# A change to a kernel

A Trainium2 kernel in Tile for eight cores. Each change is traced through the code before it is run; then its result is given, and at the end why.

## The inputs

From the reference program:

~~~python
kernel_name = 'mk_seq_postln_d1_jaxref_r8_c4c50a'
~~~

The reference program's inputs, by name, type and shape, before any split over the cores:

~~~text
L0_attn_x: bfloat16 [2, 1024, 256]
L0_attn_w_aq: bfloat16 [4, 4, 256, 128]
L0_attn_w_ak: bfloat16 [4, 256, 128]
L0_attn_w_av: bfloat16 [4, 256, 128]
L0_attn_w_ao: bfloat16 [4, 4, 128, 256]
L0_ffn_gate_w: bfloat16 [256, 64]
L0_ffn_bias: bfloat16 [64]
L0_ffn_w_gate: bfloat16 [64, 256, 96]
L0_ffn_w_up: bfloat16 [64, 256, 96]
L0_ffn_w_down: bfloat16 [64, 96, 256]
L0_ffn_ws_gate: bfloat16 [256, 96]
L0_ffn_ws_up: bfloat16 [256, 96]
L0_ffn_ws_down: bfloat16 [96, 256]
~~~

## The kernel

This version passes the check below.

~~~python
from contextlib import ExitStack
import numpy as np
import ml_dtypes
from concourse import mybir, bass
from concourse.kernels.custom_comms import mesh
F32 = mybir.dt.float32
F16 = mybir.dt.float16
BF = mybir.dt.bfloat16
A = mybir.AluOpType
AF = mybir.ActivationFunctionType
AX = mybir.AxisListType
G8 = [list(range(8))]
ET = mybir.EngineType
SCALE = float(128.0 ** -0.5)
def input_shard_spec():
    all3 = ("core_a", "core_b", "hbm")
    grp = ("core_b", "hbm")
    return {
        "L0_attn_x": ("core_a", None, None),
        "L0_attn_w_aq": (grp, None, None, None),
        "L0_attn_w_ak": (grp, None, None),
        "L0_attn_w_av": (grp, None, None),
        "L0_attn_w_ao": (grp, None, None, None),
        "L0_ffn_w_gate": (all3, None, None),
        "L0_ffn_w_up": (all3, None, None),
        "L0_ffn_w_down": (all3, None, None),
    }
def _bc(ap, d, n):
    shp = list(ap.shape)
    shp[d] = n
    return ap.broadcast_to(shp)
def _constants():
    bf = ml_dtypes.bfloat16
    pos = np.arange(1024, dtype=np.float32)[:, None]
    fr = np.power(np.float32(10000.0), -np.arange(64, dtype=np.float32) / np.float32(64))[None, :]
    ang = (pos * fr.astype(np.float32)).astype(np.float32)
    cos = np.cos(ang).astype(np.float32).T
    sin = np.sin(ang).astype(np.float32).T
    c = {}
    cs = np.stack([np.concatenate([cos, cos], 0), np.concatenate([-sin, sin], 0)], 1)
    c["cs0"] = np.ascontiguousarray(cs[:, :, 0:256]).reshape(128, 512)
    c["cs1"] = np.ascontiguousarray(cs[:, :, 256:512]).reshape(128, 512)
    c["cs2"] = np.ascontiguousarray(cs[:, :, 512:768]).reshape(128, 512)
    c["cs3"] = np.ascontiguousarray(cs[:, :, 768:1024]).reshape(128, 512)
    kk, rr_, ii = np.arange(128)[:, None, None], np.arange(8)[None, :, None], np.arange(16)[None, None, :]
    c["mask"] = np.tile(np.where(kk > ii * 8 + rr_, np.float32(-1e30), np.float32(0)).reshape(128, 128), (1, 4)).astype(bf)
    c["idf"] = np.eye(128, dtype=np.float32)
    c["idb"] = np.concatenate([np.eye(128), 0.25 * np.eye(128)], 1).astype(bf)
    k = np.arange(128)[:, None]
    m = np.arange(128)[None, :]
    c["tri"] = np.concatenate([k < m, k == m, np.ones((128, 128), bool)], 1).astype(np.float16)
    c["iota"] = np.tile(np.tile(np.arange(48) - 2047, 8)[None, :], (128, 1)).astype(np.float16)
    r = np.arange(8)
    p = np.arange(128)
    own = np.arange(2)[None, :, None] * 1024 + p[None, None, :] * 8 + r[:, None, None]
    c["own"] = np.tile(own.reshape(8, 1, 256), (1, 128, 1)).astype(np.float16)
    tid = np.arange(2)[None, None, :] * 1024 + p[:, None, None] * 8 + r[None, :, None]
    c["tid"] = tid.reshape(128, 16).astype(np.float16)
    sl = np.arange(3)[None, :] * 128 + p[:, None]
    c["sel8"] = (sl[:, :, None] // 48 == np.arange(8)).astype(np.float32).reshape(128, 24)
    return c
def _segments():
    out, j = [], 0
    for c in range(3):
        for e in range(8):
            a, b = max(e * 48, c * 128), min(e * 48 + 48, c * 128 + 128)
            if a < b:
                out.append((c, j, e, a - c * 128, b - a, a))
                j += 1
    return out
def _moe(tc, nc, sb, wk, outs, d):
    idh, hz = d["idh"], d["hz"]
    rr, gw, biasf, mhalf, idb, idf, tri, iota, tid, sel8, own = (d[k] for k in "rr gw biasf mhalf idb idf tri iota tid sel8 own".split())
    wsg, wsu, wsd, weg, weu, wed = (d[k] for k in "wsg wsu wsd weg weu wed".split())
    V, G, S, T = nc.vector, nc.gpsimd, nc.scalar, nc.tensor
    with tc.sbuf_pool(name="mo", bufs=1) as mo, tc.psum_pool(name="ps2", bufs=1) as ps, ExitStack() as es:
        es.enter_context(tc.manual_schedule(engines={ET.PE, ET.DVE, ET.Activation}))
        def psT(name, shape=(128, 512), dt=F32):
            return ps.tile(list(shape), dt, name=name, tag="T", bufs=2)
        def psG(name, shape=(128, 512), dt=F32):
            return ps.tile(list(shape), dt, name=name, tag="G", bufs=3)
        def psY(name, shape=(128, 512), dt=F32):
            return ps.tile(list(shape), dt, name=name, tag="Y", bufs=2)
        wps = ps.tile([128, 512], F32, name="wps")
        idr = idb
        def warm(n):
            for _ in range(n):
                T.matmul(wps[:], idr, wed_w, start=True, stop=True)
        wed_w = weg[:].rearrange("p e k f -> p (e k f)")[:, 0:512]
        z = sb.tile([128, 2, 256], F32, name="z")
        za = sb.tile([128, 2, 256], F32, name="za")
        zb = sb.tile([128, 256], F32, name="zb")
        V.tensor_tensor(out=za[:, 0, :], in0=rr[:, 0, :], in1=rr[:, 1, :], op=A.add)
        G.tensor_tensor(out=zb[:], in0=rr[:, 6, :], in1=rr[:, 7, :], op=A.add)
        V.tensor_tensor(out=za[:, 1, :], in0=rr[:, 4, :], in1=rr[:, 5, :], op=A.add)
        V.tensor_tensor(out=z[:, 0, :], in0=rr[:, 2, :], in1=rr[:, 3, :], op=A.add)
        V.tensor_tensor(out=z[:, 0, :], in0=z[:, 0, :], in1=za[:, 0, :], op=A.add)
        def stats(zt, b, tag):
            st = wk.tile([128, nc.vector.BN_STATS_DIM], F32, name="st")
            mv = sb.tile([128, nc.vector.BN_AGGR_DIM], F32, name="mv" + tag)
            ve = wk.tile([128, 1], F32, name="ve")
            rstd = sb.tile([128, 1], F32, name="rstd" + tag)
            V.bn_stats(out=st[:], in_=zt)
            V.bn_aggr(out=mv[:], in_=st[:])
            V.tensor_scalar(out=ve[:], in0=mv[:, 1:2], scalar1=1e-5, scalar2=None, op0=A.add)
            G.tensor_tensor(out=rstd[:], in0=ve[:], in1=mhalf[:, 0:1], op=A.pow)
            return mv, rstd
        zT = sb.tile([128, 2, 2, 128], F32, name="zT")
        warm(12)
        mvs = [stats(z[:, 0, :], 0, "a0")]
        V.tensor_tensor(out=z[:, 1, :], in0=zb[:], in1=za[:, 1, :], op=A.add)
        mvs.append(stats(z[:, 1, :], 1, "a1"))
        for b in range(2):
            pt = psT("zt", (128, 256))
            for k in range(2):
                T.transpose(pt[:, k * 128:(k + 1) * 128], z[:, b, k * 128:(k + 1) * 128], idf[:])
            S.copy(out=zT[:, b, :, :].rearrange("p k t -> p (k t)"), in_=pt[:])
        lgs = []
        for b in range(2):
            lg = psY("lg")
            for k in range(2):
                T.matmul(lg[:, 0:64], zT[:, b, k, :], gw[:, k, :], start=(k == 0), stop=(k == 1))
            lgs.append(lg)
        warm(14)
        sc = sb.tile([128, 2, 64], F32, name="sc")
        for b in range(2):
            S.activation(out=sc[:, b, :], in_=lgs[b][:, 0:64], func=AF.Sigmoid, scale=mvs[b][1][:])
        sil = wk.tile([128, 1], F32, name="sil")
        S.activation(out=sil[:], in_=mhalf[:, 0:1], func=AF.Silu)
        x1h = sb.tile([128, 2, 256], F16, name="x1h")
        for b in range(2):
            V.tensor_scalar(out=x1h[:, b, :], in0=z[:, b, :], scalar1=mvs[b][0][:, 0:1], scalar2=mvs[b][1][:], op0=A.subtract, op1=A.mult)
        xaw = mo.tile([128, 8, 2, 265], F16, name="xaw")
        mesh.tile_mesh_allgather_device(tc, xaw[:, :, :, 0:256], x1h[:], "R p b m -> S p R b m", replica_groups=G8, stream="x")
        sbt = sb.tile([128, 2, 64], F32, name="sbt")
        g8 = sb.tile([128, 16, 8], F32, name="g8")
        sbg = sbt[:].rearrange("p b (g e) -> p (b g) e", g=8)
        for b in range(2):
            V.tensor_tensor(out=sbt[:, b, :], in0=sc[:, b, :], in1=biasf[:], op=A.add)
        for g in range(16):
            V.max(out=g8[:, g, :], in_=sbg[:, g, :])
        gs = sb.tile([128, 2, 8], F32, name="gs")
        V.tensor_tensor(out=gs[:].rearrange("p b g -> p (b g)").unsqueeze(2), in0=g8[:, :, 0:1], in1=g8[:, :, 1:2], op=A.add)
        gm = sb.tile([128, 2, 8], F32, name="gm")
        for b in range(2):
            V.max(out=gm[:, b, :], in_=gs[:, b, :])
        pen = sb.tile([128, 2, 8], F32, name="pen")
        V.tensor_tensor(out=pen[:], in0=gs[:], in1=_bc(gm[:, :, 3:4], 2, 8), op=A.is_lt)
        tmp = sb.tile([128, 2, 64], F32, name="tmp")
        V.scalar_tensor_tensor(out=tmp[:].rearrange("p b (g e) -> p (b g) e", g=8), in0=_bc(pen[:].rearrange("p b g -> p (b g)").unsqueeze(2), 2, 8), scalar=-1e30, in1=sbg, op0=A.mult, op1=A.add)
        tm = sb.tile([128, 2, 8], F32, name="tm")
        for b in range(2):
            V.max(out=tm[:, b, :], in_=tmp[:, b, :])
        sel = sb.tile([128, 8, 2, 8], F16, name="sel")
        V.tensor_tensor(out=sel[:].rearrange("p s b e -> p b s e"), in0=tmp[:].rearrange("p b (s e) -> p b s e", s=8), in1=_bc(_bc(tm[:, :, 5:6], 2, 8).unsqueeze(3), 3, 8), op=A.is_ge)
        sa = mo.tile([128, 8, 16], F16, name="sa")
        mesh.tile_mesh_alltoall_device(tc, sa[:], sel[:].rearrange("p s b e -> p s (b e)"), replica_groups=G8)
        wsl = sb.tile([128, 2, 64], F32, name="wsl")
        V.tensor_tensor(out=wsl[:].rearrange("p b (s e) -> p b s e", s=8), in0=sc[:].rearrange("p b (s e) -> p b s e", s=8), in1=sel[:].rearrange("p s b e -> p b s e"), op=A.mult)
        wsum = sb.tile([128, 2], F32, name="wsum")
        V.tensor_reduce(out=wsum[:].unsqueeze(2), in_=wsl[:], axis=AX.X, op=A.add)
        V.reciprocal(out=wsum[:], in_=wsum[:])
        wn = sb.tile([128, 8, 2, 8], F16, name="wn")
        for b in range(2):
            V.tensor_scalar(out=wn[:, :, b, :], in0=wsl[:, b, :].rearrange("p (s e) -> p s e", s=8), scalar1=wsum[:, b:b + 1], scalar2=2.5, op0=A.mult, op1=A.mult)
        wa = mo.tile([128, 8, 16], F16, name="wa")
        mesh.tile_mesh_alltoall_device(tc, wa[:], wn[:].rearrange("p s b e -> p s (b e)"), replica_groups=G8, stream="w")
        x1T = sb.tile([128, 2, 256], F16, name="x1T")
        pt = psG("x1t", (128, 2, 256), F16)
        for k in range(2):
            for b in range(2):
                T.transpose(pt[:, k, b * 128:(b + 1) * 128], x1h[:, b, k * 128:(k + 1) * 128], idh[:])
        S.copy(out=x1T[:], in_=pt[:])
        pg = psG("pg")
        pu = psG("pu")
        for k in range(2):
            T.matmul(pg[0:96, 0:256], wsg[:, k, :], x1T[:, k, :], start=(k == 0), stop=(k == 1))
        for k in range(2):
            T.matmul(pu[0:96, 0:256], wsu[:, k, :], x1T[:, k, :], start=(k == 0), stop=(k == 1))
        warm(8)
        gsh = sb.tile([96, 256], F32, name="gsh")
        hs = sb.tile([96, 256], BF, name="hs")
        S.activation(out=gsh[:], in_=pg[0:96, 0:256], func=AF.Silu)
        V.tensor_tensor(out=hs[:], in0=pu[0:96, 0:256], in1=gsh[:], op=A.mult)
        L3, I1, ON = (tri[:, i * 128:(i + 1) * 128] for i in range(3))
        pp = psT("pp", (128, 8, 16))
        for k in range(8):
            T.matmul(pp[:, k:8, :], I1, sa[:, 0:8 - k, :], start=(k == 0), stop=False, skip_group_check=True)
        tot = sb.tile([128, 16], F16, name="tot")
        with nc.allow_low_precision("counts up to 8 are exact in fp16"):
            V.tensor_reduce(out=tot[:].unsqueeze(2), in_=sa[:].rearrange("p r f -> p f r"), axis=AX.X, op=A.add)
        T.matmul(pp[:], L3, _bc(tot[:].unsqueeze(1), 1, 8), start=False, stop=False, skip_group_check=True)
        T.matmul(pp[:, :, 8:16], ON, _bc(tot[:, 0:8].unsqueeze(1), 1, 8), start=False, stop=True, skip_group_check=True)
        posm = sb.tile([128, 128, 2], F16, name="posm")
        V.scalar_tensor_tensor(out=posm[:], in0=_bc(sa[:].rearrange("p r f -> p (r f)").unsqueeze(2), 2, 2), scalar=-2048.0, in1=_bc(pp[:].rearrange("p r f -> p (r f)").unsqueeze(2), 2, 2), op0=A.mult, op1=A.add)
        G.tensor_copy(out=xaw[:, :, :, 264:265].rearrange("p r b o -> p (r b) o"), in_=tid[:].unsqueeze(2))
        G.tensor_copy(out=xaw[:, :, :, 256:264], in_=wa[:].rearrange("p r (b e) -> p r b e", b=2))
        gp = [psG("gp%d" % c) for c in range(3)]
        iov = iota[:].rearrange("p (e s o) -> p e s o", e=8, o=2)
        for a in range(16):
            selm = mo.tile([128, 8, 24, 2], F16, name="selm", bufs=4)
            V.tensor_tensor(out=selm[:], in0=_bc(posm[:, a * 8:a * 8 + 8, :].unsqueeze(2), 2, 24), in1=iov, op=A.is_equal)
            sf = selm[:].rearrange("p e s o -> p (e s o)")
            for c in range(3):
                T.matmul(gp[c][:, 0:265], sf[:, c * 128:(c + 1) * 128], xaw[:, a // 2, a % 2, :], start=(a == 0), stop=(a == 15))
        xg = sb.tile([128, 3, 256], F16, name="xg")
        S.copy(out=xg[:, 0, :], in_=gp[0][:, 0:256])
        V.tensor_copy(xg[:, 1, :], gp[1][:, 0:256])
        S.copy(out=xg[:, 2, :], in_=gp[2][:, 0:256])
        tslot = sb.tile([128, 3], F16, name="tslot")
        wm = sb.tile([128, 3, 8], F32, name="wm")
        wslot = sb.tile([128, 3], F32, name="wslot")
        for c in range(3):
            V.tensor_copy(tslot[:, c:c + 1], gp[c][:, 264:265])
        ta = mo.tile([128, 8, 3], F16, name="ta")
        mesh.tile_mesh_allgather_device(tc, ta[:], tslot[:], "R p f -> S p R f", replica_groups=G8, stream="w")
        xgT = sb.tile([128, 3, 2, 128], F16, name="xgT")
        for c in range(3):
            pt = psT("xgt", (128, 2, 128), F16)
            for k in range(2):
                T.transpose(pt[:, k, :], xg[:, c, k * 128:(k + 1) * 128], idh[:])
            if c == 1:
                V.tensor_copy(xgT[:, c], pt[:])
            else:
                S.copy(out=xgT[:, c], in_=pt[:])
        for c in range(3):
            V.tensor_tensor(out=wm[:, c, :], in0=gp[c][:, 256:264], in1=sel8[:, c * 8:c * 8 + 8], op=A.mult)
        V.tensor_reduce(out=wslot[:].unsqueeze(2), in_=wm[:], axis=AX.X, op=A.add)
        taf = sb.tile([128, 24], F32, name="taf")
        ct = mo.tile([128, 3, 8, 256], BF, name="ct")
        def mk_ct(c, rs_):
            for r in rs_:
                V.tensor_scalar(out=ct[:, c, r, :], in0=own[:], scalar1=taf[:, r * 3 + c:r * 3 + c + 1], scalar2=None, op0=A.is_equal)
        pg, pu = psY("peg"), psY("peu")
        ge = sb.tile([96, 384], F32, name="ge")
        do = sb.tile([128, 3, 256], BF, name="do")
        da = mo.tile([128, 3, 8, 256], BF, name="da")
        def up(c):
            for (_, j, e, col, w, s0) in [x for x in _segments() if x[0] == c]:
                for wt, p in ((weg, pg), (weu, pu)):
                    for k in range(2):
                        T.matmul(p[0:96, s0:s0 + w], wt[:, e, k, :], xgT[:, c, k, col:col + w], start=(k == 0), stop=(k == 1))
            cs_ = slice(c * 128, c * 128 + 128)
            S.activation(out=ge[:, cs_], in_=pg[0:96, cs_], func=AF.Silu)
            for (_, j, e, col, w, s0) in [x for x in _segments() if x[0] == c]:
                V.tensor_tensor(out=hz[:, j, col:col + w], in0=pu[0:96, s0:s0 + w], in1=ge[:, s0:s0 + w], op=A.mult)
        def down(c):
            pd = psG("pd")
            sg = [x for x in _segments() if x[0] == c]
            for i, (_, j, e, col, w, s0) in enumerate(sg):
                T.matmul(pd[:, 0:256], hz[:, j, :], wed[:, e, :], start=(i == 0), stop=(i == len(sg) - 1))
            S.activation(out=do[:, c, :], in_=pd[:, 0:256], func=AF.Copy, scale=wslot[:, c:c + 1])
            mesh.tile_mesh_allgather_device(tc, da[:, c], do[:, c, :], "R p f -> S p R f", replica_groups=G8, stream="d%d" % c)
        up(0)
        up(1)
        down(0)
        up(2)
        down(1)
        V.tensor_copy(taf[:], ta[:].rearrange("p r c -> p (r c)"))
        mk_ct(0, range(8))
        down(2)
        mk_ct(1, range(8))
        mk_ct(2, range(8))
        warm(6)
        yp = [psY("y0"), psY("y1")]
        for b in range(2):
            T.matmul(yp[b][:, 0:256], hs[:, b * 128:(b + 1) * 128], wsd[:], start=True, stop=False)
            T.matmul(yp[b][:, 0:256], idh[:], x1h[:, b, :], start=False, stop=False)
        fin = sb.tile([128, 2, 256], BF, name="fin")
        fa = mo.tile([128, 2, 8, 256], BF, name="fa")
        ov = outs[0].rearrange("b (p r) m -> b p (r m)", r=8)
        for c in range(3):
            for b in range(2):
                for r in range(8):
                    T.matmul(yp[b][:, 0:256], ct[:, c, r, b * 128:(b + 1) * 128], da[:, c, r, :], start=False, stop=(c == 2 and r == 7))
        st2 = [stats(yp[b][:, 0:256], b, "b%d" % b) for b in range(2)]
        for b in range(2):
            mv, rstd = st2[b]
            V.tensor_scalar(out=fin[:, b, :], in0=yp[b][:, 0:256], scalar1=mv[:, 0:1], scalar2=rstd[:], op0=A.subtract, op1=A.mult)
            mesh.tile_mesh_allgather_device(tc, fa[:, b], fin[:, b, :], "R p f -> S p R f", replica_groups=G8, stream="d%d" % b)
            fv = fa[:, b].rearrange("p r m -> p (r m)")
            nc.sync.dma_start(out=ov[b, 0:64], in_=fv[0:64])
            nc.scalar.dma_start(out=ov[b, 64:128], in_=fv[64:128])
def kernel(tc, ins, outs):
    nc = tc.nc
    cd = {k: nc.inline_tensor(v, name="kc_" + k) for k, v in _constants().items()}
    x_in = ins["L0_attn_x"]
    wq_in, wk_in, wv_in, wo_in = (ins["L0_attn_w_" + s] for s in ("aq", "ak", "av", "ao"))
    with tc.sbuf_pool(name="sb", bufs=1) as sb, tc.sbuf_pool(name="wk", bufs=2) as wk, ExitStack() as att:
        at = att.enter_context(tc.sbuf_pool(name="at", bufs=1))
        ps = att.enter_context(tc.psum_pool(name="ps", bufs=1))
        def const(name, dt, eng, pool=None):
            tl = (pool or sb).tile([128, cd[name].shape[1]], dt, name="c_" + name)
            eng.dma_start(out=tl[:], in_=cd[name][:, :])
            return tl
        xn = at.tile([128, 8, 256], BF, name="xn")
        xv = x_in.rearrange("b (t p) m -> p (b t) m", p=128)
        wk_s = at.tile([128, 2, 128], BF, name="wk_s")
        wkr_s = at.tile([128, 2, 128], BF, name="wkr_s")
        wv_s = at.tile([128, 2, 128], BF, name="wv_s")
        wq_s = at.tile([128, 4, 2, 128], BF, name="wq_s")
        wqr_s = at.tile([128, 4, 2, 128], BF, name="wqr_s")
        pre = sb.tile([128, 1], F32, name="pre")
        nc.sync.dma_start(out=xn[:, 0:2, :], in_=xv[:, 0:2, :])
        idb2 = const("idb", BF, nc.scalar)
        idb, idq = idb2[:, 0:128], idb2[:, 128:256]
        nc.sync.dma_start(out=wk_s[:], in_=wk_in.rearrange("g (p k) d -> p (g k) d", k=2))
        cs = [const("cs0", F32, nc.scalar, at)]
        nc.sync.dma_start(out=wq_s[:], in_=wq_in.rearrange("g h (p k) d -> p (g h) k d", k=2))
        nc.sync.dma_start(out=wv_s[:], in_=wv_in.rearrange("g (p k) d -> p (g k) d", k=2))
        nc.sync.dma_start(out=xn[:, 2:4, :], in_=xv[:, 2:4, :])
        cs.append(const("cs1", F32, nc.sync, at))
        nc.sync.dma_start(out=xn[:, 4:8, :], in_=xv[:, 4:8, :])
        cs.append(const("cs2", F32, nc.sync, at))
        cs.append(const("cs3", F32, nc.sync, at))
        mask = const("mask", BF, nc.sync, at)
        idf = const("idf", F32, nc.sync)
        wo_s = at.tile([128, 4, 256], BF, name="wo_s")
        nc.sync.dma_start(out=wo_s[:], in_=wo_in.rearrange("g h d m -> d (g h) m"))
        gw_b = sb.tile([128, 2, 64], BF, name="gw_b")
        nc.sync.dma_start(out=gw_b[:], in_=ins["L0_ffn_gate_w"].rearrange("(k p) e -> p k e", p=128))
        bias_b = sb.tile([128, 64], BF, name="bias_b")
        nc.sync.dma_start(out=bias_b[:], in_=_bc(ins["L0_ffn_bias"][:].unsqueeze(0), 0, 128))
        tri = const("tri", F16, nc.sync)
        iota = const("iota", F16, nc.sync)
        tid = const("tid", F16, nc.sync)
        sel8 = const("sel8", F32, nc.sync)
        pid = nc.sync.partition_id()
        own = sb.tile([128, 256], F16, name="own")
        nc.sync.dma_start(out=own[:], in_=cd["own"][bass.ds(pid, 1), :, :].rearrange("r p f -> (r p) f"))
        wsg = sb.tile([128, 2, 96], BF, name="wsg")
        wsu = sb.tile([128, 2, 96], BF, name="wsu")
        wsd = sb.tile([96, 256], BF, name="wsd")
        nc.sync.dma_start(out=wsg[:], in_=ins["L0_ffn_ws_gate"].rearrange("(k p) f -> p k f", p=128))
        nc.sync.dma_start(out=wsu[:], in_=ins["L0_ffn_ws_up"].rearrange("(k p) f -> p k f", p=128))
        nc.sync.dma_start(out=wsd[:], in_=ins["L0_ffn_ws_down"][:, :])
        weg = sb.tile([128, 8, 2, 96], BF, name="weg")
        weu = sb.tile([128, 8, 2, 96], BF, name="weu")
        wed = sb.tile([96, 8, 256], BF, name="wed")
        nc.sync.dma_start(out=weg[:], in_=ins["L0_ffn_w_gate"].rearrange("e (k p) f -> p e k f", p=128))
        nc.sync.dma_start(out=weu[:], in_=ins["L0_ffn_w_up"].rearrange("e (k p) f -> p e k f", p=128))
        nc.sync.dma_start(out=wed[:], in_=ins["L0_ffn_w_down"].rearrange("e f m -> f e m"))
        gw = sb.tile([128, 2, 64], F32, name="gw")
        biasf = sb.tile([128, 64], F32, name="biasf")
        onem = sb.tile([128, 128], F32, name="onem")
        mhalf = sb.tile([128, 2], F32, name="mhalf")
        idh = sb.tile([128, 128], F16, name="idh")
        hz = sb.tile([96, 10, 128], BF, name="hz")
        rcs = sb.tile([128, 8, 4], F32, name="rcs")
        rs = sb.tile([128, 8, 256], F32, name="rs")
        rr = sb.tile([128, 8, 256], F32, name="rr")
        def psS(name, shape=(128, 512), dt=F32):
            return ps.tile(list(shape), dt, name=name, tag="S", bufs=4)
        def psT(name, shape=(128, 512), dt=F32):
            return ps.tile(list(shape), dt, name=name, tag="T", bufs=2)
        xT = at.tile([128, 2, 1024], BF, name="xT")
        xTp = at.tile([128, 2, 1024], BF, name="xTp")
        kh = at.tile([128, 8, 128], F16, name="kh")
        kl = at.tile([128, 8, 128], F16, name="kl")
        qh = at.tile([128, 8, 4, 128], F16, name="qh")
        ql = at.tile([128, 8, 4, 128], F16, name="ql")
        vv = at.tile([128, 8, 257], F16, name="vv")
        later = []
        ROPE_LAG = [1]
        def defer(n, f):
            later.append([n, f])
        wsrc = at.tile([128, 512], BF, name="wsrc")
        def warm(n):
            def f():
                w = psT("warm")
                for _ in range(n):
                    nc.tensor.matmul(w[:], wsrc[:, 0:128], wsrc[:], start=True, stop=True)
            return f
        def u_const():
            nc.vector.memset(wsrc[:], 0.0)
            nc.vector.memset(pre[:], 0.0)
            nc.vector.memset(vv[:, :, 128:129], 1.0)
            nc.scalar.activation(out=pre[:], in_=pre[:], func=AF.Exp)
            for j in range(10):
                nc.gpsimd.memset(hz[:, j, :], 0.0)
            nc.gpsimd.memset(mhalf[:], -0.5)
            nc.gpsimd.tensor_copy(out=wkr_s[:, :, 0:64], in_=wk_s[:, :, 64:128])
            nc.gpsimd.tensor_copy(out=wkr_s[:, :, 64:128], in_=wk_s[:, :, 0:64])
            for a, b in ((0, 64), (64, 0)):
                nc.gpsimd.tensor_copy(out=wqr_s[:, :, :, a:a + 64], in_=wq_s[:, :, :, b:b + 64])
        def u_xT(qt):
            pt = psS("xt", (128, 2, 256), BF)
            for k in range(2):
                for j in range(2):
                    nc.tensor.transpose(pt[:, k, j * 128:(j + 1) * 128], xn[:, qt * 2 + j, :].rearrange("p (m k) -> p k m", k=2)[:, k, :], idb)
            nc.vector.tensor_copy(xT[:, :, qt * 256:qt * 256 + 256], pt[:])
        def u_xTp(qt):
            sl = slice(qt * 256, qt * 256 + 256)
            for k in range(2):
                nc.scalar.copy(out=xTp[:, k, sl].rearrange("p (t r i) -> p t r i", r=8, i=16), in_=xT[:, k, sl].rearrange("p (t i r) -> p t r i", r=8, i=16))
        def rope(ws, wrs, qt, oh, ol, perm, shift, pool_lo=False):
            n = len(ws)
            sl = slice(qt * 256, qt * 256 + 256)
            cq = cs[qt][:].rearrange("p (a f) -> p a f", a=2)
            pa = psS("pa", (128, n, 256))
            for h in range(n):
                for k in range(2):
                    nc.tensor.matmul(pa[:, h, :], ws[h][:, k, :], xT[:, k, sl], start=(k == 0), stop=(k == 1))
            t1 = at.tile([128, n, 256], F32, name="t1", bufs=2)
            t2 = at.tile([128, n, 256], F32, name="t2", bufs=2)
            t3 = at.tile([128, n, 2, 128], F32, name="t3", bufs=2)
            def tab(a, p0=0, p1=128):
                t = _bc(cq[p0:p1, a:a + 1, :], 1, n) if n > 1 else cq[p0:p1, a:a + 1, :]
                return t if not perm else t.rearrange("p h (t i r) -> p h t i r", t=2, i=16)
            def src(ap):
                return ap if not perm else ap.rearrange("p h (t i r) -> p h t i r", t=2, i=16)
            def dst(ap):
                return ap if not perm else ap.rearrange("p h (t r i) -> p h t i r", t=2, i=16)
            if shift:
                nc.vector.tensor_tensor(out=dst(t1[:]), in0=src(pa[:]), in1=tab(0), op=A.mult)
                nc.vector.tensor_tensor(out=dst(t2[0:64]), in0=src(pa[64:128]), in1=tab(1, 0, 64), op=A.mult)
                nc.vector.tensor_tensor(out=dst(t2[64:128]), in0=src(pa[0:64]), in1=tab(1, 64, 128), op=A.mult)
            else:
                pb = psT("pb", (128, n, 256))
                for h in range(n):
                    for k in range(2):
                        nc.tensor.matmul(pb[:, h, :], wrs[h][:, k, :], xT[:, k, sl], start=(k == 0), stop=(k == 1))
                nc.vector.tensor_tensor(out=dst(t1[:]), in0=src(pa[:]), in1=tab(0), op=A.mult)
                nc.vector.tensor_tensor(out=dst(t2[:]), in0=src(pb[:]), in1=tab(1), op=A.mult)
            nc.gpsimd.tensor_tensor(out=t3[:].rearrange("p h t f -> p h (t f)"), in0=t1[:], in1=t2[:], op=A.add)
            t3v = t3[:].rearrange("p h t f -> p t h f")
            def back():
                nc.scalar.copy(out=oh, in_=t3v)
                defer(1, lambda: (nc.gpsimd if qt == 1 and pool_lo else nc.vector).tensor_tensor(out=ol, in0=t3v, in1=oh, op=A.subtract))
            defer(ROPE_LAG[0], back)
        def u_k(qt, shift):
            ts = slice(qt * 2, qt * 2 + 2)
            rope([wk_s], [wkr_s], qt, kh[:, ts, :].unsqueeze(2), kl[:, ts, :].unsqueeze(2), False, shift, True)
        def u_q(qt, hp, shift):
            ts = slice(qt * 2, qt * 2 + 2)
            hs = slice(hp * 2, hp * 2 + 2)
            rope([wq_s[:, hp * 2 + i] for i in range(2)], [wqr_s[:, hp * 2 + i] for i in range(2)], qt, qh[:, ts, hs, :], ql[:, ts, hs, :], True, shift, hp == 0)
        def u_v(qt):
            pv = psS("pv", (128, 2, 128))
            for j in range(2):
                for k in range(2):
                    nc.tensor.matmul(pv[:, j, :], xT[:, k, (qt * 2 + j) * 128:(qt * 2 + j + 1) * 128], wv_s[:, k, :], start=(k == 0), stop=(k == 1))
            ts = slice(qt * 2, qt * 2 + 2)
            nc.scalar.copy(out=vv[:, ts, 0:128], in_=pv[:])
            defer(1, lambda: nc.vector.tensor_tensor(out=vv[:, ts, 129:257], in0=pv[:], in1=vv[:, ts, 0:128], op=A.subtract))
        def quarter(qt, shift):
            return [lambda: u_xT(qt), lambda: u_k(qt, shift), lambda: u_q(qt, 0, shift), lambda: u_q(qt, 1, shift), lambda: u_v(qt), lambda: u_xTp(qt)]
        P = {}
        def u_S(t, kb):
            s = psS("s")
            qhf = qh[:, t, :, :].rearrange("p h q -> p (h q)")
            qlf = ql[:, t, :, :].rearrange("p h q -> p (h q)")
            pe_mask = kb == t and t < 4
            nc.tensor.matmul(s[:], kh[:, kb, :], qhf, start=True, stop=False)
            nc.tensor.matmul(s[:], kl[:, kb, :], qhf, start=False, stop=False)
            if pe_mask:
                nc.tensor.matmul(s[:], idb, mask[:], start=False, stop=False)
            nc.tensor.matmul(s[:], kh[:, kb, :], qlf, start=False, stop=True)
            p32 = at.tile([128, 512], F32, name="p32", bufs=3)
            phi = at.tile([128, 512], BF, name="phi", bufs=18)
            plo = at.tile([128, 512], BF, name="plo", bufs=18)
            nc.scalar.activation(out=phi[:], in_=s[:], func=AF.Exp, scale=SCALE)
            nc.scalar.activation(out=p32[:], in_=s[:], func=AF.Exp, scale=SCALE)
            if kb == t and not pe_mask:
                for z in (phi, p32):
                    nc.gpsimd.affine_select(out=z[:], in_=z[:], compare_op=A.is_ge, fill=0.0, base=0, pattern=[[0, 4], [1, 8], [8, 16]], channel_multiplier=-1)
            defer(2 if kb == t and not pe_mask else 1, lambda: nc.vector.tensor_tensor(out=plo[:], in0=p32[:], in1=phi[:], op=A.subtract))
            P[t, kb] = (phi, plo)
        O = {}
        def u_PV(t, h):
            hp, hh = h // 2, h % 2
            if hh == 0:
                O[t, hp] = ps.tile([128, 2, 256], F32, name="o", tag="O", bufs=2)
                O[t, hp, "n"] = wk.tile([128, 2, 128], F32, name="on")
            o, on = O[t, hp], O[t, hp, "n"]
            hsl = slice(h * 128, h * 128 + 128)
            for kb in range(t + 1):
                phi, plo = P[t, kb]
                nc.tensor.matmul(o[:, hh, 0:129], phi[:, hsl], vv[:, kb, 0:129], start=(kb == 0), stop=False)
                nc.tensor.matmul(o[:, hh, 0:128], phi[:, hsl], vv[:, kb, 129:257], start=False, stop=False, skip_group_check=True)
                nc.tensor.matmul(o[:, hh, 0:129], plo[:, hsl], vv[:, kb, 0:129], start=False, stop=(kb == t))
            if hh == 1:
                rc = rcs[:, t, hp * 2:hp * 2 + 2].unsqueeze(2)
                nc.vector.reciprocal(out=rc, in_=o[:, :, 128:129])
                nc.vector.tensor_tensor(out=on[:], in0=o[:, :, 0:128], in1=_bc(rc, 2, 128), op=A.mult)
        def u_oT(t, hp):
            ot = psT("ot", (128, 256))
            for h in range(2):
                nc.tensor.transpose(ot[:, h * 128:h * 128 + 128], O[t, hp, "n"][:, h, :], idf[:])
            oh = wk.tile([128, 256], F16, name="oh")
            ol = wk.tile([128, 256], F16, name="ol")
            nc.scalar.copy(out=oh[:], in_=ot[:])
            nc.vector.tensor_tensor(out=ol[:], in0=ot[:], in1=oh[:], op=A.subtract)
            O[t, hp, "T"] = (oh, ol)
        def u_proj(t, hp):
            oh, ol = O[t, hp, "T"]
            if hp == 0:
                O[t, "r"] = psT("rp", (128, 256))
            rp = O[t, "r"]
            for h in range(2):
                nc.tensor.matmul(rp[:], oh[:, h * 128:h * 128 + 128], wo_s[:, hp * 2 + h, :], start=(hp == 0 and h == 0), stop=False, skip_group_check=True)
            if hp == 0:
                for k in range(2):
                    nc.tensor.matmul(rp[:].rearrange("p (m k) -> p k m", k=2)[:, k, :], xTp[:, k, t * 128:t * 128 + 128], idq, start=False, stop=False, skip_group_check=True)
            for h in range(2):
                nc.tensor.matmul(rp[:], ol[:, h * 128:h * 128 + 128], wo_s[:, hp * 2 + h, :], start=False, stop=(hp == 1 and h == 1), skip_group_check=True)
            if hp == 1:
                nc.scalar.copy(out=rs[:, t, :], in_=rp[:])
                mesh.tile_mesh_alltoall_device(tc, rr[t * 16:(t + 1) * 16, :, :], rs[:, t, :], "R (S a) c -> S a R c", replica_groups=G8)
        def u_gate():
            nc.gpsimd.memset(onem[:], 1.0 / 256.0)
            nc.gpsimd.tensor_copy(out=idh[:], in_=idb)
            nc.gpsimd.tensor_copy(out=gw[:], in_=gw_b[:])
            nc.gpsimd.tensor_copy(out=biasf[:], in_=bias_b[:])
            gm = psT("gmean")
            for k in range(2):
                nc.tensor.matmul(gm[:, 0:64], onem[:], gw[:, k, :], start=(k == 0), stop=(k == 1))
            nc.vector.tensor_tensor(out=gw[:], in0=gw[:], in1=_bc(gm[:, 0:64].unsqueeze(1), 1, 2), op=A.subtract)
        def S_units(t):
            return [(lambda kb=kb: u_S(t, kb)) for kb in [t] + list(range(t))]
        def merge(*lists):
            items = [((i + 0.5) / len(a), n, f) for n, a in enumerate(lists) if a for i, f in enumerate(a)]
            return [f for _, _, f in sorted(items, key=lambda z: z[:2])]
        if True:
            u_const()
            q0, q1, q2, q3 = (quarter(i, i >= 2) for i in range(4))
            def flush():
                while later:
                    later.pop(0)[1]()
            def emit(f):
                if f is flush:
                    return f()
                old = later[:]
                del later[:]
                f()
                new = later[:]
                del later[:]
                for d in old:
                    d[0] -= 1
                    if d[0] <= 0:
                        d[1]()
                    else:
                        later.append(d)
                later.extend(new)
            S0, S1 = S_units(0), S_units(1)
            for u in [warm(6)] + q0[:5] + [q1[0], q1[1], flush, S0[0], q1[2], S1[0], q1[3], S1[1], q1[4], flush, q0[5], q1[5]]:
                emit(u)
            ROPE_LAG[0] = 2
            extra = {0: q2[0:2], 1: q2[2:4], 2: q2[4:], 3: q3[0:3], 4: q3[3:] + [u_gate]}
            pend = []
            for t in range(8):
                a = merge(S_units(t + 1) if 0 < t < 7 else [], extra.get(t, []))
                flush()
                b = [(lambda h=h: u_PV(t, h)) for h in range(4)]
                seq = merge(b, a) if t else b + a
                nb = 0
                for f in seq:
                    emit(f)
                    if f in b:
                        nb += 1
                        if nb == 1 and pend:
                            pend.pop(0)()
                        elif nb == 2 and pend:
                            pend.pop(0)()
                        elif nb == 3:
                            u_oT(t, 0)
                        elif nb == 4:
                            u_proj(t, 0)
                pend = [lambda t=t: u_oT(t, 1), lambda t=t: u_proj(t, 1)]
                if t == 7:
                    sg = wk.tile([128, 1], F32, name="sg")
                    nc.scalar.activation(out=sg[:], in_=rcs[:, 7, 3:4], func=AF.Sigmoid)
                    for f in pend:
                        f()
            assert not later
        att.close()
        _moe(tc, nc, sb, wk, outs, dict(rr=rr, idh=idh, hz=hz, rcs=rcs, gw=gw, biasf=biasf, mhalf=mhalf, idb=idb, idf=idf, tri=tri, iota=iota, tid=tid, sel8=sel8, own=own, wsg=wsg, wsu=wsu, wsd=wsd, weg=weg, weu=weu, wed=wed))
~~~

## The check

Each version is built for the chip and then run in the instruction-level simulator with its race detector on. The run must end, and the outputs must be finite and agree with the reference within bounds. A version can fail by a data race, a semaphore race, a deadlock, NaN or inf, wrong values, a read of memory that it has not written, or a refusal by the build. The simulator fills memory that was never written with NaN and refuses most reads of bytes that still belong to an earlier tile. Tile gives a tile its slot at its first write; tiles of one tag take their slots in the order in which the code first writes them, while other ready work may be reordered; a deadlock over slots is found when the kernel is built.

## Change 1, to the kernel above

~~~diff
--- before.py
+++ after.py
@@ -57,7 +57,7 @@
     tid = np.arange(2)[None, None, :] * 1024 + p[:, None, None] * 8 + r[None, :, None]
     c["tid"] = tid.reshape(128, 16).astype(np.float16)
     sl = np.arange(3)[None, :] * 128 + p[:, None]
-    c["sel8"] = (sl[:, :, None] // 48 == np.arange(8)).astype(np.float32).reshape(128, 24)
+    c["sel8"] = (2.5 * (sl[:, :, None] // 48 == np.arange(8))).astype(np.float32).reshape(128, 24)
     return c
 def _segments():
     out, j = [], 0
@@ -121,17 +121,32 @@
             for k in range(2):
                 T.matmul(lg[:, 0:64], zT[:, b, k, :], gw[:, k, :], start=(k == 0), stop=(k == 1))
             lgs.append(lg)
-        warm(14)
         sc = sb.tile([128, 2, 64], F32, name="sc")
         for b in range(2):
             S.activation(out=sc[:, b, :], in_=lgs[b][:, 0:64], func=AF.Sigmoid, scale=mvs[b][1][:])
-        sil = wk.tile([128, 1], F32, name="sil")
-        S.activation(out=sil[:], in_=mhalf[:, 0:1], func=AF.Silu)
         x1h = sb.tile([128, 2, 256], F16, name="x1h")
         for b in range(2):
             V.tensor_scalar(out=x1h[:, b, :], in0=z[:, b, :], scalar1=mvs[b][0][:, 0:1], scalar2=mvs[b][1][:], op0=A.subtract, op1=A.mult)
         xaw = mo.tile([128, 8, 2, 265], F16, name="xaw")
         mesh.tile_mesh_allgather_device(tc, xaw[:, :, :, 0:256], x1h[:], "R p b m -> S p R b m", replica_groups=G8, stream="x")
+        x1T = sb.tile([128, 2, 256], F16, name="x1T")
+        pt = psG("x1t", (128, 2, 256), F16)
+        for k in range(2):
+            for b in range(2):
+                T.transpose(pt[:, k, b * 128:(b + 1) * 128], x1h[:, b, k * 128:(k + 1) * 128], idh[:])
+        S.copy(out=x1T[:], in_=pt[:])
+        sil = wk.tile([128, 1], F32, name="sil")
+        S.activation(out=sil[:], in_=mhalf[:, 0:1], func=AF.Silu)
+        pg = psY("pg")
+        pu = psY("pu")
+        for k in range(2):
+            T.matmul(pg[0:96, 0:256], wsg[:, k, :], x1T[:, k, :], start=(k == 0), stop=(k == 1))
+        for k in range(2):
+            T.matmul(pu[0:96, 0:256], wsu[:, k, :], x1T[:, k, :], start=(k == 0), stop=(k == 1))
+        gsh = sb.tile([96, 256], F32, name="gsh")
+        hs = sb.tile([96, 256], BF, name="hs")
+        S.activation(out=gsh[:], in_=pg[0:96, 0:256], func=AF.Silu)
+        warm(16)
         sbt = sb.tile([128, 2, 64], F32, name="sbt")
         g8 = sb.tile([128, 16, 8], F32, name="g8")
         sbg = sbt[:].rearrange("p b (g e) -> p (b g) e", g=8)
@@ -161,31 +176,14 @@
         V.tensor_reduce(out=wsum[:].unsqueeze(2), in_=wsl[:], axis=AX.X, op=A.add)
         V.reciprocal(out=wsum[:], in_=wsum[:])
         wn = sb.tile([128, 8, 2, 8], F16, name="wn")
-        for b in range(2):
-            V.tensor_scalar(out=wn[:, :, b, :], in0=wsl[:, b, :].rearrange("p (s e) -> p s e", s=8), scalar1=wsum[:, b:b + 1], scalar2=2.5, op0=A.mult, op1=A.mult)
+        V.tensor_tensor(out=wn[:].rearrange("p s b e -> p b s e"), in0=wsl[:].rearrange("p b (s e) -> p b s e", s=8), in1=_bc(_bc(wsum[:].unsqueeze(2), 2, 8).unsqueeze(3), 3, 8), op=A.mult)
         wa = mo.tile([128, 8, 16], F16, name="wa")
         mesh.tile_mesh_alltoall_device(tc, wa[:], wn[:].rearrange("p s b e -> p s (b e)"), replica_groups=G8, stream="w")
-        x1T = sb.tile([128, 2, 256], F16, name="x1T")
-        pt = psG("x1t", (128, 2, 256), F16)
-        for k in range(2):
-            for b in range(2):
-                T.transpose(pt[:, k, b * 128:(b + 1) * 128], x1h[:, b, k * 128:(k + 1) * 128], idh[:])
-        S.copy(out=x1T[:], in_=pt[:])
-        pg = psG("pg")
-        pu = psG("pu")
-        for k in range(2):
-            T.matmul(pg[0:96, 0:256], wsg[:, k, :], x1T[:, k, :], start=(k == 0), stop=(k == 1))
-        for k in range(2):
-            T.matmul(pu[0:96, 0:256], wsu[:, k, :], x1T[:, k, :], start=(k == 0), stop=(k == 1))
-        warm(8)
-        gsh = sb.tile([96, 256], F32, name="gsh")
-        hs = sb.tile([96, 256], BF, name="hs")
-        S.activation(out=gsh[:], in_=pg[0:96, 0:256], func=AF.Silu)
-        V.tensor_tensor(out=hs[:], in0=pu[0:96, 0:256], in1=gsh[:], op=A.mult)
         L3, I1, ON = (tri[:, i * 128:(i + 1) * 128] for i in range(3))
         pp = psT("pp", (128, 8, 16))
         for k in range(8):
             T.matmul(pp[:, k:8, :], I1, sa[:, 0:8 - k, :], start=(k == 0), stop=False, skip_group_check=True)
+        warm(1)
         tot = sb.tile([128, 16], F16, name="tot")
         with nc.allow_low_precision("counts up to 8 are exact in fp16"):
             V.tensor_reduce(out=tot[:].unsqueeze(2), in_=sa[:].rearrange("p r f -> p f r"), axis=AX.X, op=A.add)
@@ -200,6 +198,8 @@
         for a in range(16):
             selm = mo.tile([128, 8, 24, 2], F16, name="selm", bufs=4)
             V.tensor_tensor(out=selm[:], in0=_bc(posm[:, a * 8:a * 8 + 8, :].unsqueeze(2), 2, 24), in1=iov, op=A.is_equal)
+            if a == 6:
+                V.tensor_tensor(out=hs[:], in0=pu[0:96, 0:256], in1=gsh[:], op=A.mult)
             sf = selm[:].rearrange("p e s o -> p (e s o)")
             for c in range(3):
                 T.matmul(gp[c][:, 0:265], sf[:, c * 128:(c + 1) * 128], xaw[:, a // 2, a % 2, :], start=(a == 0), stop=(a == 15))
@@ -215,6 +215,7 @@
         ta = mo.tile([128, 8, 3], F16, name="ta")
         mesh.tile_mesh_allgather_device(tc, ta[:], tslot[:], "R p f -> S p R f", replica_groups=G8, stream="w")
         xgT = sb.tile([128, 3, 2, 128], F16, name="xgT")
+        warm(2)
         for c in range(3):
             pt = psT("xgt", (128, 2, 128), F16)
             for k in range(2):
@@ -251,13 +252,15 @@
                 T.matmul(pd[:, 0:256], hz[:, j, :], wed[:, e, :], start=(i == 0), stop=(i == len(sg) - 1))
             S.activation(out=do[:, c, :], in_=pd[:, 0:256], func=AF.Copy, scale=wslot[:, c:c + 1])
             mesh.tile_mesh_allgather_device(tc, da[:, c], do[:, c, :], "R p f -> S p R f", replica_groups=G8, stream="d%d" % c)
+        warm(1)
         up(0)
         up(1)
         down(0)
+        V.tensor_copy(taf[:], ta[:].rearrange("p r c -> p (r c)"))
+        mk_ct(0, range(2))
         up(2)
         down(1)
-        V.tensor_copy(taf[:], ta[:].rearrange("p r c -> p (r c)"))
-        mk_ct(0, range(8))
+        mk_ct(0, range(2, 8))
         down(2)
         mk_ct(1, range(8))
         mk_ct(2, range(8))
~~~

### Trace

1. The hunks in order.
 - `sel8` constant: the 0/1 table becomes 0/2.5, same shape 128x24, F32.
 - `warm(14)` goes. The shared-expert front end (`x1T`, `pt`, `pg`, `pu`, `gsh`) moves up behind the "x" gather, `sil` moves behind the `x1T` copy, and `pg`/`pu` move from tag G (3 slots) to tag Y (2 slots). `warm(16)` is added.
 - `wn`: two `tensor_scalar` become one `tensor_tensor` without 2.5.
 - The old front-end block with `warm(8)` goes, and `warm(1)` stands inside the `pp` accumulation.
 - The `hs` multiply moves into the selection loop at `a == 6`.
 - `warm(2)` before the `xgt` transposes, `warm(1)` before `up(0)`.
 - The `taf` copy and `mk_ct(0, range(2))` move before `up(2)`; `mk_ct(0, range(2, 8))` stays after `down(1)`.

2. Does the factor 2.5 survive exactly once? `wn` is now `wsl * (1/wsum)`. It travels through `wa` into `xaw[:, :, :, 256:264]`, through the one-hot matmul into `gp[c][:, 256:264]`, and then `wm[:, c, :]` takes `in1=sel8[:, c * 8:c * 8 + 8]`. `sel8` has no other reader. For slot 0, expert 0, the factor is 2.5; other experts get 0. `wslot` sums eight terms of which one is non-zero, giving 2.5 times the weight. The old path scaled before the F16 rounding, the new one after; the relative error is of the same size. `2.5 * bool array` is a float array before `astype`, and 2.5 is exact in F32.

3. Is the new `wn` instruction well shaped? Output `wn` is [128, 8, 2, 8], rearranged to p b s e: [128, 2, 8, 8]. `in0` is `wsl` [128, 2, 64] split to [128, 2, 8, 8]. `in1`: `wsum` [128, 2], unsqueezed to [128, 2, 1], broadcast to [128, 2, 8], unsqueezed and broadcast to [128, 2, 8, 8] with steps 1, 0, 0. For b=1, s=3, e=5 it reads `wsum[:, 1]`, the same scalar as the old loop. All operands have three free dims and start at partition 0. `wsum` holds the reciprocal from the preceding VectorE line, and the dependency is an ordinary tracked tile dependency. Both inputs lie in SBUF, in the same quadrant, so the cross-quadrant hazard of the Trainium skill's VectorE page does not arise.

4. Do the tag Y slots turn over? First writes in PE order: lg0, lg1, pg, pu, peg, peu, y0, y1, on two slots.
 - pg needs lg0's release, whose last reader is `sc[:, 0, :]` on ACT. That activation needs only the logits and `mvs[0]`. It stands before the `x1T` copy in ACT order, so nothing behind it holds it up.
 - pu needs lg1, read by the second sigmoid: the same reasoning.
 - peg needs pg, whose last reader is the `gsh` activation.
 - peu needs pu, whose last reader is now `hs` at `a == 6`. PE first writes peu in `up(0)`, after all 16 loop trips. The question is whether DVE can reach `hs` without PE reaching `up(0)`; step 5 runs it.
 - y0 and y1 need peg and peu, last read in `up(2)`, which precedes them on ACT and DVE.

5. Selection loop by hand. `selm` has 4 slots. Trips 0 to 3 fill them. Trip 4 waits for PE's trip 0 matmuls, trip 6 for PE's trip 2, and then DVE issues `hs`. `hs` waits on `pu` (PE wrote it before `warm(16)` and `pp`) and on `gsh` (ACT, after pg). PE trip 2 needs `selm` 2, already issued, and `xaw`. PE's trip 6 needs `selm` 6, issued before `hs`; trip 7 needs DVE past `hs`. On no side does `hs` wait for a later PE instruction. The last trip, 15, waits for PE's trip 11 only. `up(0)` then finds `hs` done, so the chain has no cycle.

6. ACT order: two sigmoids, `x1T` copy, `sil`, `gsh`, later `xg`. The `x1T` copy waits for PE transposes, which wait for `x1h` on DVE, which waits for `mvs` and z. DVE after `x1h` goes to `sbt`, which needs `sc`, already earlier on ACT. PE order: lg, x1t transposes, pg, pu, warm, pp. PE blocks at the transposes until `x1h`; `x1h` needs `rstd` from GpSimd, independent of PE. This closes.

7. Tag G: x1t, gp0, gp1, gp2, pd, pd, pd on three slots. gp2 takes x1t's slot after the `x1T` copy. The first pd needs gp0 released by the ACT `xg` copy, `tslot` and `wm`, all issued before `up(0)` on their engines. Bank total: T 2 + G 3 + Y 2 + `wps` 1 = 8, unchanged.

8. Names. `pg` and `pu` are bound to the Y tiles through the loop and rebound to "peg"/"peu" after it; `hs` at `a == 6` still sees the shared-expert `pu`, and `up` sees the new ones at call time. `pt` is rebound per use. `idh` and `x1h` exist before the moved transposes. `hs` is written before its read in `yp`, over all 96 by 256 values, with one PSUM input, F32.

9. Does `warm(1)` between the `pp` matmuls disturb the accumulation? The Trainium skill's PSUM page states that a first matmul clears written-bits over its own 2 KiB bank in the quadrants it writes. `wps` holds a bank of its own, and `pp` holds a T bank, so the bits of `pp` stay set for the `L3` and `ON` matmuls. The other `warm` calls likewise write only `wps`, which nothing reads; `weg` and `idb` are loaded.

10. The early `taf` copy: DVE now waits for the `ta` gather before `up(2)`'s multiplies. Could the gather need something behind that wait? It is fed by `tslot`, issued on DVE well before `up(0)`, on every core, and its stream "w" predecessor `wa` is fed earlier still. The order of the collective calls in `_moe` is unchanged: x, sel, w, ta, d0, d1, d2 and then the two gathers into `fa`. PE in `up(2)` needs only `xgT`; `down(2)` waits for DVE, whose added wait is the one for `ta`. The mesh body is not printed; the visible inputs form no cycle. `mk_ct(0, …)` covers r = 0, 1 and then 2 to 7, all eight, each after `taf`; c = 1 and 2 are whole.

11. Weighing. The riskiest new access is `hs` reading `pu` from a two-slot tag late in the loop, since peu reuses that slot; it closes because `hs` is issued at `a == 6`, before PE needs DVE for trips 7 to 15, and those precede `up(0)`. The scale change balances between `wn` and `sel8`. No fault is found on any schedule traced, so the version is expected to pass.

Verdict before the run: it passes the check (chance of passing: 93 in 100).

### Result

The version passed the check.

## Why change 1 passed

A near version deadlocked:

~~~text
concourse.bass_interp.DeadlockException: Deadlock detected!
Tile selm_1789 (needed by I-1790, InstTensorTensor from kernel.py::200) is waiting for a slot of tag 'selm' (without tag= or offset=, a tile's tag is its name) of pool 'mo' (bufs=4); all of that tag's slots are held by selm_1769, selm_1774, selm_1779, selm_1784.
Tile gp2_1768 (needed by I-1773, InstMatmult from kernel.py::205) is waiting for a slot of tag 'G' of pool 'ps2' (bufs=3); all of that tag's slots are held by gp0_1766, gp1_1767, pu_1668.
If the tiles on a line above must be live at the same time, raise bufs= for their tag or give some of them another tag.
[cut]
~~~

From that version to this one:

~~~diff
--- before.py
+++ after.py
@@ -138,6 +138,6 @@
         sil = wk.tile([128, 1], F32, name="sil")
         S.activation(out=sil[:], in_=mhalf[:, 0:1], func=AF.Silu)
-        pg = psG("pg")
-        pu = psG("pu")
+        pg = psY("pg")
+        pu = psY("pu")
         for k in range(2):
             T.matmul(pg[0:96, 0:256], wsg[:, k, :], x1T[:, k, :], start=(k == 0), stop=(k == 1))
~~~

The place most likely to break is the tag that holds `pu` while `hs` waits until `a == 6` in the selection loop. In this version the line is `pu = psY("pu")`, so `pu` sits in one of tag Y's two slots. The next tile to want that slot is `peu`, first written in `up(0)`, after all 16 trips; by then `hs` has read `pu`. Tag G then holds only `x1t`, `gp0`, `gp1`, `gp2` before the `pd` tiles, and once `S.copy(out=x1T[:], in_=pt[:])` has freed `x1t`, the three slots serve `gp0`, `gp1` and `gp2`.

The near version has `psG` on the same two lines. Its G order is `x1t`, `pg`, `pu`, `gp0`, `gp1`, `gp2` on three slots. `gp0` and `gp1` take the slots of `x1t` and `pg`; `gp2` must wait for `pu`, exactly as the message lists: "gp0_1766, gp1_1767, pu_1668". `pu` is freed by `hs`, which DVE issues after the seventh `selm`. Four `selm` slots fill, the fifth `selm` waits for trip 0's matmuls, and the matmul into `gp2` is one of them. The rule, from the message and the statement on slots under "The check": a tile that at its first write finds all of its tag's slots held waits until one of them is released.

On a chip. No chip run of this version is shown, and a pass in the simulator leaves that open.

The trace in hindsight. The forecast was right. Steps 4 and 5 decided it: step 4 put `peg` and `peu` after the loop in tag Y's order, and step 5 showed that `hs` waits on no later PE instruction. Step 7 supplies the other half, that G no longer holds `pu` when `gp2` is first written. Recounted: T 2, G 3, Y 2 and `wps` 1 make 8 banks; the `wn` operands are [128, 2, 8, 8]; 2.5 enters once.

No step's conclusion is false. Step 10's "needs only `xgT`" is too narrow: Tile also holds the `up(2)` matmuls behind the reads of the same `peg` and `peu` banks in `up(1)`, but those reads are issued before the `taf` copy, so no cycle arises. Step 10 left the unprinted mesh body open; the pass settles that for the simulator only.

To carry over. When a PSUM tile's last reader is moved into a loop behind a rotating buffer, list the later tiles of its tag and check that none of them needs its slot inside that loop before the reader is issued.
